# Reordering of the tail of the query projection and of the self-attention output projection across the PE, Scalar and Vector streams

A Trainium2 kernel in raw Bass, reviewed for correctness before it was run.

## The reference

~~~python
import numpy as np
import jax
import jax.numpy as jnp
def _softmax(x, axis=-1):
    return jax.nn.softmax(x, axis=axis)
def _gelu(x):
    return jax.nn.gelu(x, approximate=True)
def _silu(x):
    return jax.nn.silu(x)
def _sigmoid(x):
    return jax.nn.sigmoid(x)
def _layernorm(x, axis=-1, eps=1e-05):
    m = jnp.mean(x, axis=axis, keepdims=True)
    v = jnp.var(x, axis=axis, keepdims=True)
    return (x - m) / jnp.sqrt(v + eps)
def _scatter_add(tgt, idx, src, axis=0):
    return tgt.at[idx].add(src)
def _segment_sum(src, seg, n):
    return jax.ops.segment_sum(src, seg, n)
kernel_name = 'mk_perceiver_d1_seqx_r4_68333a'
def setup_inputs(seed: int=0):
    np.random.seed(seed)
    _w = jnp.asarray
    def _rec_inputs():
        import jax
        import jax.numpy as jnp
        _rk = jax.random.key(seed)
        x = -0.0005207 + 1.001 * jax.random.normal(jax.random.fold_in(_rk, 1), (1, 256, 1024), jnp.float32)
        _lenS = 256 - jax.random.randint(jax.random.fold_in(_rk, 7), (1,), 0, max(1, 256 // 4) + 1, jnp.int32)
        _lenS2 = 4096 - jax.random.randint(jax.random.fold_in(_rk, 8), (1,), 0, max(1, 4096 // 4) + 1, jnp.int32)
        _ctx_4096P = jax.random.normal(jax.random.fold_in(_rk, 11), (1, 16, 1024), jnp.float32)
        _ctx_4096c = jax.random.dirichlet(jax.random.fold_in(_rk, 511), 0.3 * jnp.ones((16,), jnp.float32), (1, 4096))
        _ctx_4096t = jnp.einsum('bsk,bkd->bsd', _ctx_4096c, _ctx_4096P)
        _ctx_4096t = _ctx_4096t * jax.lax.rsqrt(jnp.mean(jnp.square(_ctx_4096t)) + 1e-12) * 0.953939
        ctx_4096 = -0.00010331 + 0.999899 * (_ctx_4096t + 0.3 * jax.random.normal(jax.random.fold_in(_rk, 611), (1, 4096, 1024), jnp.float32))
        return (x, ctx_4096)
    x, ctx_4096 = _rec_inputs()
    def _L0_xattn_setup():
        import jax, jax.numpy as jnp
        import numpy as np
        HEADS = 32
        KV_HEADS = 8
        HEAD_DIM = 128
        EPS = 1e-06
        def rms_norm(x, w):
            var = jnp.mean(jnp.square(x.astype(jnp.float32)), axis=-1, keepdims=True)
            return (x.astype(jnp.float32) * jax.lax.rsqrt(var + EPS)).astype(x.dtype) * w
        key = jax.random.key(seed)
        ks = jax.random.split(key, 6)
        bsz, n_lat, seq, hidden = (8, 64, 1024, 1024)
        return {'latents': jax.random.normal(ks[0], (bsz, n_lat, hidden), jnp.float32), 'context': jax.random.normal(ks[1], (bsz, seq, hidden), jnp.float32), 'Wq': jax.random.normal(ks[2], (hidden, HEADS * HEAD_DIM), jnp.float32) * 0.02, 'Wk': jax.random.normal(ks[3], (hidden, KV_HEADS * HEAD_DIM), jnp.float32) * 0.02, 'Wv': jax.random.normal(ks[4], (hidden, KV_HEADS * HEAD_DIM), jnp.float32) * 0.02, 'Wo': jax.random.normal(ks[5], (HEADS * HEAD_DIM, hidden), jnp.float32) * 0.02, 'q_norm_w': jnp.ones((HEAD_DIM,), jnp.float32), 'k_norm_w': jnp.ones((HEAD_DIM,), jnp.float32)}
    _L0_xattn_all = _L0_xattn_setup()
    _L0_xattn_in = {k: v for k, v in _L0_xattn_all.items() if k in ('Wq', 'Wk', 'Wv', 'Wo', 'q_norm_w', 'k_norm_w')}
    del _L0_xattn_all
    def _L0_attn_setup():
        import jax, jax.numpy as jnp
        import numpy as np
        DIM = 1024
        N_HEADS = 32
        N_KV_HEADS = 8
        HEAD_DIM = DIM // N_HEADS
        N_REP = N_HEADS // N_KV_HEADS
        THETA = 10000.0
        B, S = (4, 256)
        def _rope_cos_sin(seq_len):
            freqs = 1.0 / THETA ** (jnp.arange(0, HEAD_DIM, 2, dtype=jnp.float32) / HEAD_DIM)
            t = jnp.arange(seq_len, dtype=jnp.float32)
            ang = jnp.outer(t, freqs)
            return (jnp.cos(ang), jnp.sin(ang))
        def _apply_rope(x, cos, sin):
            xr = x[..., 0::2]
            xi = x[..., 1::2]
            c = cos[None, :, None, :]
            s = sin[None, :, None, :]
            out_r = xr * c - xi * s
            out_i = xr * s + xi * c
            return jnp.stack([out_r, out_i], axis=-1).reshape(x.shape)
        key = jax.random.key(seed)
        ks = jax.random.split(key, 5)
        sc = 1.0 / np.sqrt(DIM).astype(np.float32)
        x = jax.random.normal(ks[0], (B, S, DIM), jnp.float32)
        wq = jax.random.normal(ks[1], (DIM, N_HEADS * HEAD_DIM), jnp.float32) * sc
        wk = jax.random.normal(ks[2], (DIM, N_KV_HEADS * HEAD_DIM), jnp.float32) * sc
        wv = jax.random.normal(ks[3], (DIM, N_KV_HEADS * HEAD_DIM), jnp.float32) * sc
        wo = jax.random.normal(ks[4], (N_HEADS * HEAD_DIM, DIM), jnp.float32) * sc
        return {'x': x, 'wq': wq, 'wk': wk, 'wv': wv, 'wo': wo}
    _L0_attn_all = _L0_attn_setup()
    _L0_attn_in = {k: v for k, v in _L0_attn_all.items() if k in ('wq', 'wk', 'wv', 'wo')}
    del _L0_attn_all
    def _L0_ffn_setup():
        import jax, jax.numpy as jnp
        import numpy as np
        B, T, D_IN, D_OUT = (8, 512, 1024, 1024)
        N_LORAS, RANK = (16, 32)
        SCALING = 1.0
        key = jax.random.key(seed)
        ks = jax.random.split(key, 8)
        std = 1.0 / D_IN ** 0.5
        x = jax.random.normal(ks[0], (B, T, D_IN), dtype=jnp.float32)
        idx = jax.random.randint(ks[1], (B,), 0, N_LORAS)
        gate = jax.nn.one_hot(idx, N_LORAS, dtype=jnp.float32)
        kernel = jax.random.normal(ks[2], (D_IN, D_OUT), dtype=jnp.float32) * std
        bias = jnp.zeros((D_OUT,), dtype=jnp.float32)
        lora_A = jax.random.normal(ks[3], (N_LORAS, RANK, D_IN), dtype=jnp.float32) * std
        lora_B = jax.random.normal(ks[4], (N_LORAS, D_OUT, RANK), dtype=jnp.float32) * 0.01
        lora_A_shared = jax.random.normal(ks[5], (RANK, D_IN), dtype=jnp.float32) * std
        lora_B_shared = jax.random.normal(ks[6], (D_OUT, RANK), dtype=jnp.float32) * 0.01
        return {'x': x, 'gate': gate, 'kernel': kernel, 'bias': bias, 'lora_A': lora_A, 'lora_B': lora_B, 'lora_A_shared': lora_A_shared, 'lora_B_shared': lora_B_shared}
    _L0_ffn_all = _L0_ffn_setup()
    _L0_ffn_in = {k: v for k, v in _L0_ffn_all.items() if k in ('gate', 'kernel', 'bias', 'lora_A', 'lora_B', 'lora_A_shared', 'lora_B_shared')}
    del _L0_ffn_all
    return {'x': x, 'ctx_4096': ctx_4096, 'L0_xattn_Wq': _L0_xattn_in['Wq'], 'L0_xattn_Wk': _L0_xattn_in['Wk'], 'L0_xattn_Wv': _L0_xattn_in['Wv'], 'L0_xattn_Wo': _L0_xattn_in['Wo'], 'L0_xattn_q_norm_w': _L0_xattn_in['q_norm_w'], 'L0_xattn_k_norm_w': _L0_xattn_in['k_norm_w'], 'L0_attn_wq': _L0_attn_in['wq'], 'L0_attn_wk': _L0_attn_in['wk'], 'L0_attn_wv': _L0_attn_in['wv'], 'L0_attn_wo': _L0_attn_in['wo'], 'L0_ffn_gate': _L0_ffn_in['gate'], 'L0_ffn_kernel': _L0_ffn_in['kernel'], 'L0_ffn_bias': _L0_ffn_in['bias'], 'L0_ffn_lora_A': _L0_ffn_in['lora_A'], 'L0_ffn_lora_B': _L0_ffn_in['lora_B'], 'L0_ffn_lora_A_shared': _L0_ffn_in['lora_A_shared'], 'L0_ffn_lora_B_shared': _L0_ffn_in['lora_B_shared']}
def reference(x, ctx_4096, L0_xattn_Wq, L0_xattn_Wk, L0_xattn_Wv, L0_xattn_Wo, L0_xattn_q_norm_w, L0_xattn_k_norm_w, L0_attn_wq, L0_attn_wk, L0_attn_wv, L0_attn_wo, L0_ffn_gate, L0_ffn_kernel, L0_ffn_bias, L0_ffn_lora_A, L0_ffn_lora_B, L0_ffn_lora_A_shared, L0_ffn_lora_B_shared):
    import jax
    import jax.numpy as jnp
    def _L0_xattn_ref(latents, context, Wq, Wk, Wv, Wo, q_norm_w, k_norm_w):
        import jax, jax.numpy as jnp
        import numpy as np
        HEADS = 32
        KV_HEADS = 8
        HEAD_DIM = 128
        EPS = 1e-06
        def rms_norm(x, w):
            var = jnp.mean(jnp.square(x.astype(jnp.float32)), axis=-1, keepdims=True)
            return (x.astype(jnp.float32) * jax.lax.rsqrt(var + EPS)).astype(x.dtype) * w
        bsz, q_len, hidden = latents.shape
        kv = jnp.concatenate([context, latents], axis=1)
        kv_len = kv.shape[1]
        groups = HEADS // KV_HEADS
        q = (latents @ Wq).reshape(bsz, q_len, HEADS, HEAD_DIM).transpose(0, 2, 1, 3)
        k = (kv @ Wk).reshape(bsz, kv_len, KV_HEADS, HEAD_DIM).transpose(0, 2, 1, 3)
        v = (kv @ Wv).reshape(bsz, kv_len, KV_HEADS, HEAD_DIM).transpose(0, 2, 1, 3)
        q = rms_norm(q, q_norm_w)
        k = rms_norm(k, k_norm_w)
        qg = q.reshape(bsz, KV_HEADS, groups, q_len, HEAD_DIM)
        scale = 1.0 / np.sqrt(HEAD_DIM)
        scores = jnp.einsum('bhgqd,bhkd->bhgqk', qg, k) * scale
        probs = jax.nn.softmax(scores.astype(jnp.float32), axis=-1).astype(q.dtype)
        out = jnp.einsum('bhgqk,bhkd->bhgqd', probs, v)
        out = out.reshape(bsz, HEADS, q_len, HEAD_DIM).transpose(0, 2, 1, 3)
        out = out.reshape(bsz, q_len, HEADS * HEAD_DIM)
        return out @ Wo
    def _L0_attn_ref(x, wq, wk, wv, wo):
        import jax, jax.numpy as jnp
        import numpy as np
        DIM = 1024
        N_HEADS = 32
        N_KV_HEADS = 8
        HEAD_DIM = DIM // N_HEADS
        N_REP = N_HEADS // N_KV_HEADS
        THETA = 10000.0
        B, S = (4, 256)
        def _rope_cos_sin(seq_len):
            freqs = 1.0 / THETA ** (jnp.arange(0, HEAD_DIM, 2, dtype=jnp.float32) / HEAD_DIM)
            t = jnp.arange(seq_len, dtype=jnp.float32)
            ang = jnp.outer(t, freqs)
            return (jnp.cos(ang), jnp.sin(ang))
        def _apply_rope(x, cos, sin):
            xr = x[..., 0::2]
            xi = x[..., 1::2]
            c = cos[None, :, None, :]
            s = sin[None, :, None, :]
            out_r = xr * c - xi * s
            out_i = xr * s + xi * c
            return jnp.stack([out_r, out_i], axis=-1).reshape(x.shape)
        bsz, seq_len, _ = x.shape
        q = (x @ wq).reshape(bsz, seq_len, N_HEADS, HEAD_DIM)
        k = (x @ wk).reshape(bsz, seq_len, N_KV_HEADS, HEAD_DIM)
        v = (x @ wv).reshape(bsz, seq_len, N_KV_HEADS, HEAD_DIM)
        cos, sin = _rope_cos_sin(seq_len)
        q = _apply_rope(q, cos, sin)
        k = _apply_rope(k, cos, sin)
        k = jnp.repeat(k, N_REP, axis=2)
        v = jnp.repeat(v, N_REP, axis=2)
        scores = jnp.einsum('bqhd,bkhd->bhqk', q, k) / np.float32(np.sqrt(HEAD_DIM))
        mask = jnp.triu(jnp.full((seq_len, seq_len), -jnp.inf, dtype=scores.dtype), k=1)
        scores = scores + mask
        attn = jax.nn.softmax(scores.astype(jnp.float32), axis=-1).astype(q.dtype)
        out = jnp.einsum('bhqk,bkhd->bqhd', attn, v).reshape(bsz, seq_len, N_HEADS * HEAD_DIM)
        return out @ wo
    def _L0_ffn_ref(x, gate, kernel, bias, lora_A, lora_B, lora_A_shared, lora_B_shared):
        import jax, jax.numpy as jnp
        import numpy as np
        B, T, D_IN, D_OUT = (8, 512, 1024, 1024)
        N_LORAS, RANK = (16, 32)
        SCALING = 1.0
        base_out = jnp.matmul(x, kernel) + bias
        b = gate.shape[0]
        x_flat = x.reshape(b, -1, x.shape[-1])
        A_eff = jnp.einsum('bn,nri->bri', gate, lora_A)
        B_eff = jnp.einsum('bn,nor->bor', gate, lora_B)
        Ax = jnp.einsum('bri,bti->btr', A_eff, x_flat)
        delta_flat = jnp.einsum('bor,btr->bto', B_eff, Ax)
        Ax_s = jnp.einsum('ri,bti->btr', lora_A_shared, x_flat)
        delta_flat = delta_flat + jnp.einsum('or,btr->bto', lora_B_shared, Ax_s)
        delta = delta_flat.reshape(x.shape[:-1] + (kernel.shape[-1],))
        return base_out + (SCALING * delta).astype(base_out.dtype)
    x = x + _L0_xattn_ref(_layernorm(x, axis=-1), ctx_4096, L0_xattn_Wq, L0_xattn_Wk, L0_xattn_Wv, L0_xattn_Wo, L0_xattn_q_norm_w, L0_xattn_k_norm_w)
    x = x + _L0_attn_ref(_layernorm(x, axis=-1), L0_attn_wq, L0_attn_wk, L0_attn_wv, L0_attn_wo)
    x = x + _L0_ffn_ref(_layernorm(x, axis=-1), L0_ffn_gate, L0_ffn_kernel, L0_ffn_bias, L0_ffn_lora_A, L0_ffn_lora_B, L0_ffn_lora_A_shared, L0_ffn_lora_B_shared)
    return x
_drawn_inputs = setup_inputs
def setup_inputs(seed=0):
    import zlib
    import numpy as np
    out = dict(_drawn_inputs(seed))
    spreads = {'L0_xattn_q_norm_w': (1.0, 0.6),
     'L0_xattn_k_norm_w': (1.0, 0.6),
     'L0_ffn_bias': (0.0, 0.1)}
    factors = {}
    for name, (base, spread) in spreads.items():
        noise = np.random.default_rng([zlib.crc32(name.encode()), seed]).standard_normal(out[name].shape)
        drawn = base * np.exp(spread * noise) if base else spread * noise
        out[name] = jnp.asarray(drawn.astype(out[name].dtype))
    for name, factor in factors.items():
        out[name] = (out[name] * factor).astype(out[name].dtype)
    return out
~~~

## The kernel before

This version passed the check below.

Parts that the change does not touch are left out, as marked.

~~~python
from contextlib import ExitStack
import numpy as np
import concourse.bass as bass
from concourse import mybir
F32 = mybir.dt.float32
F32R = mybir.dt.float32r
ALU = mybir.AluOpType
ACT = mybir.ActivationFunctionType
AX = mybir.AxisListType
P = 128
BANK = 512
ROWS = 256
ROW_TILES = ROWS // P
HID = 1024
HID_TILES = HID // P
CTX = 4096
CTX_TILES = CTX // P
KEYS = CTX + ROWS
KEY_TILES = KEYS // P
HEADS = 32
KV_HEADS = 8
GROUP = HEADS // KV_HEADS
DIM = 128
LN_EPS = 1e-5
RMS_EPS = 1e-6
SELF_DIM = HID // HEADS
LORAS = 16
RANK = 32
LORA_BATCH = 8
ROWS_PER_GATE = ROWS // LORA_BATCH
NEGATIVE = -1e30
PASSES = ((0, 0), (0, 1), (1, 0))
# ... lines 33 to 37 left out
class Core:
    def __init__(self, nc, stack):
        self.nc, self.stack = nc, stack
        self.psum = stack.enter_context(nc.psum_tensor("psum", [P, 8, BANK], F32))
# ... lines 42 to 45 left out
    def sbuf(self, name, shape, dtype=F32, stack=None):
        return (stack or self.stack).enter_context(self.nc.sbuf_tensor(name, shape, dtype))
    def sem(self, name):
        return self.stack.enter_context(self.nc.semaphore(name))
def layer_norm_statistics(eng, rows, stats, mv, done, to_pool):
    for t in range(ROW_TILES):
# ... lines 52 to 56 left out
        eng.tensor_scalar(mv[:, t, 2:3], mv[:, t, 1:2], LN_EPS, None, ALU.add).then_inc(to_pool, 1)
def layer_norm_tile(eng, rows, normed, stats, mv, t, done, to_pool, from_pool):
    for half in range(2):
        eng.bn_stats(stats[:, t, half, :], rows[:, t, half * BANK:(half + 1) * BANK]).then_inc(done, 1)
# ... lines 61 to 71 left out
SHARED_WORDS = 2 * KEYS + KEY_TILES * DIM + GROUP * 2 * ROWS
# ... lines 73 to 84 left out
class Projection:
    HEADS = 2
# ... lines 87 to 108 left out
    def load_outputs(self, eng, i, par):
        eng.dma_start(self.outT[:, par, :, :, :].bitcast(F32),
                      self.o_scratch[:, bass.ds((2 * i + par) * self.HEADS, self.HEADS), :, :]).then_inc(self.s_o[par], 16)
    def high(self, eng, i, par, g):
        eng.wait_ge(self.s_w[par], 16 * (i + 1))
        eng.activation(self.w_part[0][:, par, g, :], self.w_raw[:, par, g, :], ACT.Copy).then_inc(self.s_whi, 1)
    def low(self, eng, i, par, g):
        eng.wait_ge(self.s_whi, (2 * i + par) * self.HEADS + g + 1)
        eng.tensor_tensor(self.w_part[1][:, par, g, :], self.w_raw[:, par, g, :],
                          self.w_part[0][:, par, g, :].bitcast(F32), ALU.subtract).then_inc(self.s_wlo, 1)
CHUNKS = -(-KEYS // BANK)
def chunk_columns(c):
    return c * BANK, min(BANK, KEYS - c * BANK)
def project_inputs(core, a, own, shared, q_scratch, k_scratch, v_scratch):
    nc, ps = core.nc, core.psum
    KV = KV_HEADS * DIM
    T_BANK, K_BANK, V_BANK, KEYS_BANK = 0, 2, 4, 6
    LAST = CTX_TILES // 2 - 1
    LATENT = KEY_TILES // 2 - 1
    PIECES = 2 * HID_TILES
    Q_PAIRS = KV_HEADS // 2
# ... lines 130 to 181 left out
    with nc.Block() as block:
        @block.sync
        def _(eng):
            ctx = a["ctx"].rearrange("b (t p) n -> p (b t) n", p=P)
            wq = a["Wq"].rearrange("(k p) n -> p k n", p=P)
            def load(i, par):
                wait(eng, s_t, 2 * i + par - 1)
                eng.dma_start(rows[:, par, :], ctx[:, bass.ds(2 * i + par, 1), :].rearrange("p o n -> p (o n)")).then_inc(s_rows[par], 16)
            def load_weights(n):
# ... lines 191 to 272 left out
        def _(eng):
            def transposes(i, par, latent=False):
# ... lines 275 to 280 left out
                for k in range(HID_TILES):
                    mm = eng.transpose(ps[:, T_BANK + k // 4, (k % 4) * P:(k % 4 + 1) * P],
                                       rows[:, par, k * P:(k + 1) * P], core.ident[:, :])
                mm.then_inc(s_t, 1)
            def product(bank, par, w_part, ready):
                for k in range(HID_TILES):
                    if ready is not None:
                        eng.wait_ge(s_wlo, ready + k + 1)
                    for n, (s, m) in enumerate(PASSES):
                        for half in range(2):
                            mm = eng.matmul(ps[:, bank + half, :], rowsT[s][:, par, k, :],
                                            w_part[m][:, k, half * BANK:(half + 1) * BANK],
                                            start=(k == 0 and n == 0), stop=(k == HID_TILES - 1 and n == 2))
                return mm
            def products(i, par, first=False):
                t = 2 * i + par
# ... lines 297 to 312 left out
            transposes(LAST, 1)
            products(LAST, 0)
            transposes(LATENT, 0, latent=True)
            products(LAST, 1)
            transposes(LATENT, 1, latent=True)
            products(LATENT, 0)
            products(LATENT, 1)
            def q_products(i, par, between=()):
                c = 2 * i + par
                bank = (K_BANK, T_BANK)[par]
                if isinstance(i, int) and i == 0:
                    eng.wait_ge((s_krow, s_lo)[par], KEY_TILES)
                else:
                    eng.wait_ge(s_qrow, c - 1)
                for h in range(4):
                    if between and h >= 2:
                        turn_keys(between[2 * h - 4])
                        turn_keys(between[2 * h - 3])
                    eng.wait_ge(s_wlo, PIECES + 4 * c + h + 1)
                    for k in (2 * h, 2 * h + 1):
                        for t in range(ROW_TILES):
                            for n, (s, m) in enumerate(PASSES):
                                mm = eng.matmul(ps[:, bank + t, :], rowsT[s][:, t, k, :],
                                                wk_part[m][:, k, par * BANK:(par + 1) * BANK],
                                                start=(k == 0 and n == 0), stop=(k == HID_TILES - 1 and n == 2))
                mm.then_inc(s_q, 1)
            def q_transposes(i, par):
                c = 2 * i + par
                if isinstance(i, int) and c == 0:
                    eng.wait_ge(s_vrow, KEY_TILES)
                wait(eng, s_qrow, c + 1)
                wait(eng, s_qlo, c)
                for t in range(ROW_TILES):
# ... lines 346 to 348 left out
                mm.then_inc(s_qt, 1)
            def turn_keys(c):
                at, width = chunk_columns(c)
                eng.wait_ge(shared.s_kraw, 16)
# ... lines 353 to 358 left out
            q_products(0, 1)
            q_transposes(0, 0)
            with eng.Fori(1, Q_PAIRS - 1) as i:
                q_products(i, 0)
                q_transposes(i - 1, 1)
                q_products(i, 1)
                q_transposes(i, 0)
            i = Q_PAIRS - 1
            turn_keys(0)
            turn_keys(1)
            q_products(i, 0)
            turn_keys(2)
            turn_keys(3)
            q_transposes(i - 1, 1)
            q_products(i, 1, between=(4, 5, 6, 7))
            q_transposes(i, 0)
            turn_keys(CHUNKS - 1)
            q_transposes(i, 1)
        @block.scalar
        def _(eng):
            def split_weights(n):
                eng.wait_ge(s_w[n % 4], 16 * (n // 4 + 1))
                part = (wk_part, wv_part)[n // HID_TILES][0]
                eng.activation(part[:, n % HID_TILES, :], w_buffer(n), ACT.Copy).then_inc(s_whi, 1)
            def high(i, par):
                t = 2 * i + par
                wait(eng, s_t, t + 1)
                wait(eng, s_v, t - 1)
                eng.activation(rowsT[0][:, par, :, :],
                               ps[:, T_BANK:T_BANK + 2, :].rearrange("p b (k n) -> p (b k) n", n=P),
                               ACT.Copy).then_inc(s_hi, 1)
            def squares(product, count, bank, number):
                eng.wait_ge(product, count)
                wait(eng, s_sum, number)
                eng.activation(square[:, :].rearrange("p (b n) -> p b n", n=BANK), ps[:, bank:bank + 2, :],
                               ACT.Square).then_inc(s_sq, 1)
            def copy_v(i, par):
# ... lines 396 to 399 left out
            def drain(i, par):
                squares(s_k, 2 * i + par + 1, K_BANK, 2 * i + par)
                copy_v(i, par)
            high(0, 0)
            split_weights(0)
            split_weights(1)
            high(0, 1)
            for n in range(2, PIECES):
                split_weights(n)
            with eng.Fori(0, LAST) as i:
                drain(i, 0)
                high(i + 1, 0)
                drain(i, 1)
                high(i + 1, 1)
# ... lines 414 to 429 left out
            def q_squares(i, par):
                c = 2 * i + par
                squares(s_q, c + 1, (K_BANK, T_BANK)[par], KEY_TILES + c)
            def q_high(i, par):
                eng.wait_ge(s_qt, 2 * i + par + 1)
                wait(eng, s_qst[par], 32 * i)
# ... lines 436 to 449 left out
            with eng.Fori(1, Q_PAIRS - 1) as i:
                q_split(i, 0)
                q_squares(i - 1, 1)
                q_high(i - 1, 0)
                q_split(i, 1)
                q_squares(i, 0)
                q_high(i - 1, 1)
            i = Q_PAIRS - 1
            q_split(i, 0)
            high_keys(0)
            high_keys(1)
            q_squares(i - 1, 1)
            q_high(i - 1, 0)
            q_split(i, 1)
            q_squares(i, 0)
            high_keys(2)
            high_keys(3)
            q_high(i - 1, 1)
            for c in range(4, CHUNKS - 1):
                high_keys(c)
            q_squares(i, 1)
            q_high(i, 0)
            high_keys(CHUNKS - 1)
            q_high(i, 1)
        @block.vector
        def _(eng):
            def split_weights(n):
                eng.wait_ge(s_whi, n + 1)
                part = (wk_part, wv_part)[n // HID_TILES]
                eng.tensor_tensor(part[1][:, n % HID_TILES, :], w_buffer(n),
                                  part[0][:, n % HID_TILES, :].bitcast(F32), ALU.subtract).then_inc(s_wlo, 1)
            def low(i, par):
                wait(eng, s_hi, 2 * i + par + 1)
                eng.tensor_tensor(rowsT[1][:, par, :, :],
                                  ps[:, T_BANK:T_BANK + 2, :].rearrange("p b (k n) -> p (b k) n", n=P),
                                  rowsT[0][:, par, :, :].bitcast(F32), ALU.subtract).then_inc(s_lo, 1)
            def scales(number):
# ... lines 487 to 493 left out
            def norm(i, par):
                scales(2 * i + par)
                wait(eng, s_kst[par], 16 * i)
                eng.tensor_tensor(k_out[:, par, :].rearrange("p (h d) -> p h d", d=DIM),
                                  ps[:, K_BANK:K_BANK + 2, :].rearrange("p b (h d) -> p (b h) d", d=DIM),
                                  over_last(small[:, 2, :], (P, KV_HEADS, DIM)), ALU.mult).then_inc(s_krow, 1)
            low(0, 0)
            split_weights(0)
            split_weights(1)
            low(0, 1)
            for n in range(2, PIECES):
                split_weights(n)
            norm(0, 0)
            low(1, 0)
            norm(0, 1)
            low(1, 1)
# ... lines 510 to 521 left out
            eng.wait_ge(s_rstd, ROW_TILES)
            eng.wait_ge(s_t, CTX_TILES)
            for t in range(ROW_TILES):
                eng.tensor_scalar(rows[:, t, :], core.x[:, t, :], mv[:, t, 0:1], mv[:, t, 3:4],
# ... lines 526 to 537 left out
            def q_norm(i, par):
# ... lines 539 to 542 left out
                eng.tensor_tensor(rows[:, par, :].rearrange("p (h d) -> p h d", d=DIM),
                                  ps[:, bank:bank + 2, :].rearrange("p b (h d) -> p (b h) d", d=DIM),
                                  over_last(small[:, 2, :], (P, KV_HEADS, DIM)), ALU.mult).then_inc(s_qrow, 1)
            def q_low(i, par):
                eng.wait_ge(s_qhi, 2 * i + par + 1)
                for t in range(ROW_TILES):
# ... lines 549 to 562 left out
            with eng.Fori(1, Q_PAIRS - 1) as i:
                q_split(i, 0)
                q_norm(i - 1, 1)
                q_low(i - 1, 0)
                q_split(i, 1)
                q_norm(i, 0)
                q_low(i - 1, 1)
            i = Q_PAIRS - 1
            q_split(i, 0)
            low_keys(0)
            low_keys(1)
            q_norm(i - 1, 1)
            q_low(i - 1, 0)
            q_split(i, 1)
            q_norm(i, 0)
            low_keys(2)
            low_keys(3)
            q_low(i - 1, 1)
            for c in range(4, CHUNKS - 1):
                low_keys(c)
            q_norm(i, 1)
            q_low(i, 0)
            low_keys(CHUNKS - 1)
            q_low(i, 1)
def cross_attention(core, shared, out, own, q_scratch, k_scratch, v_scratch, o_scratch):
    nc, ps = core.nc, core.psum
    STEPS = KEY_TILES // 2
    UNITS = 2 * CHUNKS
    S_BANK, T_BANK, O_BANK, AUX = 0, 3, 5, 7
    QK_AT = [(2 * s, 2 * s + 1) if s < 4 else (s + 4,) if s < 12 else (16, 17) if s == 12 else () for s in range(STEPS)]
    TURN_AT = {1: 0, 2: 1, 3: 2, 4: 3, 6: 4, 8: 5, 10: 6, 12: 7, 13: 8}
    SPLIT_AT = {5: (0, 0), 6: (0, 1), 7: (1, 0), 8: (1, 1), 11: (2, 0), 12: (2, 1), 14: (3, 0), 15: (3, 1)}
    PRODUCT_AT = {7: (0, 0), 9: (0, 1), 11: (1, 0), 13: (1, 1)}
    EARLY_EXP = {13: (0,), 14: (1,), 15: (2, 3), 16: (4,)}
    LATE_EXP = {s: (s + 5,) for s in range(UNITS - 5)}
    SUM_AT, SPREAD_AT = 13, 15
    keysT, k_raw, queries = shared.keysT, shared.k_raw, shared.queries
# ... lines 600 to 640 left out
    def norm_output(eng, j, m):
        G = 4 * j + m
# ... lines 643 to 647 left out
    def split_output(eng, j, m):
        G = 4 * j + m
# ... lines 650 to 660 left out
    with nc.Block() as block:
        @block.sync
        def _(eng):
# ... lines 664 to 705 left out
            def project_outputs(c):
                wait(eng, out.s_mm, c - 1)
                for n in range(2):
                    eng.wait_ge(s_ost[n], 16 * (c + 1))
# ... lines 710 to 736 left out
        def _(eng):
            def turn_keys(j, c):
                at, width = chunk_columns(c)
                if c == 0:
# ... lines 741 to 783 left out
            def spread_sums(j, m):
                G = 4 * j + m
# ... lines 786 to 789 left out
                eng.matmul(ps[:, AUX, 0:ROWS], core.ones[:, :], diag[:, :, :].rearrange("p t n -> p (t n)"),
                           start=True, stop=True).then_inc(s_bc, 1)
            def project(c, g):
                if (c, g) == (0, 0):
                    eng.wait_ge(s_se, UNITS * HEADS)
# ... lines 795 to 799 left out
                if g == out.HEADS - 1:
                    mm.then_inc(out.s_mm, 1)
            for n in range(UNITS):
                unit(0, 0, n)
# ... lines 804 to 825 left out
        def _(eng):
# ... lines 827 to 856 left out
            def body(j):
                for m in range(GROUP):
                    more = not (final(j) and m == GROUP - 1)
                    j1, m1 = (j, m + 1) if m < GROUP - 1 else (j + 1, 0)
                    for p in range(STEPS):
# ... lines 862 to 872 left out
                        if m == GROUP - 1 and final(j) and p in SPLIT_AT:
                            c, g = SPLIT_AT[p]
                            wait(eng, out.s_mm, c - 1)
                            out.high(eng, c // 2, c % 2, g)
                        if p == SPREAD_AT:
# ... lines 878 to 880 left out
        def _(eng):
# ... lines 882 to 886 left out
            def drain_unit(j, m, n):
                at, width = chunk_columns(n // 2)
                r, c = n % 2, n // 2
                G = 4 * j + m
# ... lines 891 to 898 left out
            def maximum(j, m):
                G = 4 * j + m
# ... lines 901 to 910 left out
            def invert_sums(j, m):
                G = 4 * j + m
# ... lines 913 to 952 left out
ADAPTER_WORDS = ROW_TILES * (HID + 2 * 6 + 4) + HID + HID_TILES * RANK + 2 * HID_TILES * BANK
# ... lines 954 to 975 left out
class SelfBuffers:
    QKV = HID + 2 * KV_HEADS * SELF_DIM
    QK = HID + KV_HEADS * SELF_DIM
    TURNED = HID // (GROUP * SELF_DIM)
    def __init__(self, core, stack):
        QK, QKV, TURNED = self.QK, self.QKV, self.TURNED
# ... lines 982 to 1007 left out
    BESIDE = HID_TILES - 2
    def load_piece(self, eng, a, k):
        wait(eng, self.s_wlo, k)
        KV = KV_HEADS * SELF_DIM
# ... lines 1012 to 1022 left out
def project_attention(core, a, shared, out, own, norm_output, split_output, store):
    nc, ps = core.nc, core.psum
    LAST_HEAD = KV_HEADS - 1, GROUP - 1
    PAIRS = HEADS // out.HEADS // 2
    s_mm = out.s_mm
    s_xd = core.sem("p_x_sums")
    with nc.Block() as block:
        @block.sync
        def _(eng):
            def load(i, par):
                c = 2 * i + par
                eng.wait_ge(out.s_wlo, out.HEADS * (c - 1))
                out.load_weights(eng, i, par)
                eng.wait_ge(s_mm, c - 1)
                for n in range(2):
                    eng.wait_ge(shared.s_ost[n], 16 * (c + 1))
# ... lines 1039 to 1053 left out
        def _(eng):
            def products(i, par):
                c = 2 * i + par
                eng.wait_ge(out.s_o[par], 16 * (i + 1))
                for g in range(out.HEADS):
                    eng.wait_ge(out.s_wlo, out.HEADS * c + g + 1)
                    for t in range(ROW_TILES):
                        mm = out.product(eng, ps, par, t, g, False, False)
                mm.then_inc(s_mm, 1)
            with eng.Fori(1, PAIRS - 1) as i:
                products(i, 0)
                products(i, 1)
            for t in range(ROW_TILES):
                for par in range(2):
                    eng.wait_ge(out.s_o[par], 16 * PAIRS)
                    for g in range(out.HEADS):
                        eng.wait_ge(out.s_wlo, out.HEADS * (2 * PAIRS - 2 + par) + g + 1)
                        mm = out.product(eng, ps, par, t, g, False, par == 1 and g == out.HEADS - 1)
                mm.then_inc(s_mm, 1)
        @block.gpsimd
        def _(eng):
# ... lines 1075 to 1077 left out
        def _(eng):
            def split(i, par):
                eng.wait_ge(s_mm, 2 * i + par - 1)
                for g in range(out.HEADS):
                    out.high(eng, i, par, g)
# ... lines 1083 to 1090 left out
        def _(eng):
# ... lines 1092 to 1102 left out
            for t in range(ROW_TILES):
                eng.wait_ge(s_mm, 2 * PAIRS - 1 + t)
                eng.tensor_tensor(core.x[:, t, :].rearrange("p (b n) -> p b n", n=BANK),
                                  ps[:, out.banks(t), :],
# ... lines 1107 to 1110 left out
def self_attention(core, a, own, adapters):
    nc, ps = core.nc, core.psum
    QKV, QK = own.QKV, own.QK
    STEPS = ROW_TILES * KV_HEADS
    SCALE = float(1.0 / np.sqrt(SELF_DIM))
    HALF = SELF_DIM // 2
# ... lines 1117 to 1149 left out
    SECOND_AT = (2, 3, 4, 5)
    with nc.Block() as block:
# ... lines 1152 to 1173 left out
        def _(eng):
            def turn_rows(src, t, bank, step=1):
                for k in range(HID_TILES):
                    mm = eng.transpose(ps[:, bank + step * (k // 4), (k % 4) * P:(k % 4 + 1) * P],
                                       src[:, t, k * P:(k + 1) * P], core.ident[:, :])
                return mm
            def turn_normed(t):
                eng.wait_ge(s_ln, 4 * (t + 1))
                wait(eng, s_lo, t)
                turn_rows(normed, t, 6).then_inc(s_t, 1)
            copies = k_copies[:, :, :, :, :].rearrange("p t j g d -> p t (j g d)")
            def turn_first(n):
                if n == 0:
                    eng.wait_ge(s_rope, 1)
                    turn_rows(qk, 0, 3, 4).then_inc(s_qt, 1)
                else:
                    eng.wait_ge(s_kc, 1)
                    eng.wait_ge(s_rp, 4)
                    eng.wait_ge(s_v, 1)
                    turn_rows(copies, 0, 0).then_inc(s_qt, 1)
            turn_normed(0)
            for t in range(ROW_TILES):
                eng.wait_ge(s_lo, t + 1)
                for k in range(HID_TILES):
# ... lines 1198 to 1203 left out
                    for n, (s, m) in enumerate(PASSES):
                        for b in range(QKV // BANK):
                            mm = eng.matmul(ps[:, 4 * t + b, :], xT[s][:, k, t * P:(t + 1) * P],
                                            w_part[m][:, k, b * BANK:(b + 1) * BANK],
                                            start=(k == 0 and n == 0), stop=(k == HID_TILES - 1 and n == 2))
                mm.then_inc(s_mm, 1)
            def turn_second(n):
                if n == 0:
# ... lines 1212 to 1222 left out
            def score(x):
                t, j = x // KV_HEADS, x % KV_HEADS
                wait(eng, s_masked, x)
                for r in range(GROUP):
                    at = slice(r * SELF_DIM, (r + 1) * SELF_DIM)
# ... lines 1228 to 1236 left out
                                           scores[:, x % 3, r, k * P:(k + 1) * P], core.ident[:, :])
                mm.then_inc(s_pt, 1)
            def weigh(x):
                t, j = x // KV_HEADS, x % KV_HEADS
                eng.wait_ge(s_pa, x + 1)
                wait(eng, s_out, x - 1)
                for r in range(GROUP):
                    for k in range(t + 1):
                        mm = eng.matmul(ps[r * SELF_DIM:(r + 1) * SELF_DIM, 6 + x % 2, 0:P],
                                        v[:, k, j * SELF_DIM:(j + 1) * SELF_DIM],
                                        probsT[:, x % 2, k, r * P:(r + 1) * P], start=(k == 0), stop=(k == t))
                mm.then_inc(s_pv, 1)
            def turn_out(x):
                eng.wait_ge(s_oc, x + 1)
                eng.transpose(ps[:, 6 + x % 2, P:2 * P], own.stepT[:, x % 2, :], core.ident[:, :]).then_inc(s_ot, 1)
            def project(t, bank):
                eng.wait_ge(s_lo, ROW_TILES + t + 1)
                for k in range(HID_TILES):
                    if (t, k) == (0, HID_TILES // 2):
                        eng.wait_ge(s_out, STEPS)
                        turn_rows(normed, 1, 4).then_inc(s_t, 1)
                    eng.wait_ge(s_wlo, k + 1)
                    for n, (s, m) in enumerate(PASSES):
                        for half in range(2):
                            mm = eng.matmul(ps[:, bank + half, :], xT[s][:, k, t * P:(t + 1) * P],
                                            w_part[m][:, k, half * BANK:(half + 1) * BANK],
                                            start=(k == 0 and n == 0), stop=(k == HID_TILES - 1 and n == 2))
                mm.then_inc(s_mm, 1)
            eng.wait_ge(s_qta, 1)
            eng.wait_ge(s_kta, 1)
            score(0)
            score(1)
            eng.wait_ge(s_rp, 8)
            eng.wait_ge(s_v, ROW_TILES)
            for x in range(STEPS):
                if x in SECOND_AT:
                    turn_second(SECOND_AT.index(x))
                if x + 2 == KV_HEADS:
                    eng.wait_ge(s_qta, 3)
                    eng.wait_ge(s_kta, 3)
                if x + 2 < STEPS:
                    score(x + 2)
                turn_probs(x)
                if x > 0:
                    weigh(x - 1)
                if x > 1:
                    turn_out(x - 2)
            eng.wait_ge(s_out, KV_HEADS)
            eng.wait_ge(s_masked, STEPS)
            turn_rows(normed, 0, 0).then_inc(s_t, 1)
            weigh(STEPS - 1)
            turn_out(STEPS - 2)
            turn_out(STEPS - 1)
            project(0, 2)
            project(1, 6)
        @block.scalar
        def _(eng):
            def split(k):
                eng.wait_ge(s_w[k % 2], 16 * (k // 2 + 1))
                eng.activation(w_part[0][:, k, 0:HID], w_raw[:, k % 2, 0:HID], ACT.Copy).then_inc(s_whi, 1)
            def high(t, count, bank):
                eng.wait_ge(s_t, count)
                eng.activation(xT[0][:, :, t * P:(t + 1) * P],
                               ps[:, bank:bank + 2, :].rearrange("p b (k n) -> p (b k) n", n=P),
                               ACT.Copy).then_inc(s_hi, 1)
            def copy_keys(t):
                eng.wait_ge(s_rope, t + 1)
                eng.activation(k_copies[:, t, :, :, :],
                               qk[:, t, HID:QK].rearrange("p (j d) -> p j d", d=SELF_DIM).unsqueeze(2)
                               .broadcast_to([P, KV_HEADS, GROUP, SELF_DIM]), ACT.Copy).then_inc(s_kc, 1)
            for t in range(ROW_TILES):
                high(t, t + 1, 6)
                own.high_piece(eng, own.BESIDE + t)
            for t in range(ROW_TILES):
                eng.wait_ge(s_mm, t + 1)
                eng.activation(v[:, t, :], ps[:, 4 * t + 2, QK - 2 * BANK:BANK], ACT.Copy).then_inc(s_v, 1)
                if t == 0:
                    copy_keys(0)
                    eng.wait_ge(s_qt, 1)
                    for half, bank in enumerate((3, 7)):
                        ins = eng.activation(qT[:, GROUP * half:GROUP * (half + 1), 0:P],
                                             ps[:, bank, :].rearrange("p (k n) -> p k n", n=P), ACT.Copy)
                    ins.then_inc(s_qta, 1)
            def exponential(x):
# ... lines 1321 to 1325 left out
                ins.then_inc(s_exp, 1)
            def copy_out(x):
                eng.wait_ge(s_pv, x + 1)
                wait(eng, s_ot, x - 1)
                eng.activation(own.stepT[:, x % 2, :], ps[:, 6 + x % 2, 0:P], ACT.Copy).then_inc(s_oc, 1)
            exponential(0)
            for x in range(STEPS):
                if x + 1 < STEPS:
                    exponential(x + 1)
                eng.wait_ge(s_pt, x + 1)
                wait(eng, s_pv, x - 1)
                tiles = x // KV_HEADS + 1
                eng.activation(probsT[:, x % 2, 0:tiles, :], ps[:, 4:4 + tiles, :], ACT.Copy).then_inc(s_pa, 1)
                if x > 0:
                    copy_out(x - 1)
                if x == SECOND_AT[0]:
                    copy_keys(1)
                if x + 1 in SECOND_AT[:2]:
                    half = SECOND_AT.index(x + 1)
                    eng.wait_ge(s_qt, 3 + half)
                    eng.activation(qT[:, GROUP * half:GROUP * (half + 1), P:ROWS],
                                   ps[:, 5, :].rearrange("p (k n) -> p k n", n=P), ACT.Copy).then_inc(s_qta, 1)
                if x % 2:
                    split(x // 2)
            high(0, ROW_TILES + 1, 0)
            copy_out(STEPS - 1)
            high(1, ROW_TILES + 2, 4)
        @block.vector
        def _(eng):
            def split(k):
                eng.wait_ge(s_whi, k + 1)
                eng.tensor_tensor(w_part[1][:, k, 0:HID], w_raw[:, k % 2, 0:HID],
                                  w_part[0][:, k, 0:HID].bitcast(F32), ALU.subtract).then_inc(s_wlo, 1)
            def low(t, count, bank):
                eng.wait_ge(s_hi, count)
                eng.tensor_tensor(xT[1][:, :, t * P:(t + 1) * P],
                                  ps[:, bank:bank + 2, :].rearrange("p b (k n) -> p (b k) n", n=P),
                                  xT[0][:, :, t * P:(t + 1) * P].bitcast(F32), ALU.subtract).then_inc(s_lo, 1)
            for t in range(ROW_TILES):
                low(t, t + 1, 6)
                if t == 0:
                    layer_norm_tile(eng, core.x, normed, stats, mv, 1, s_ln, s_var, s_rstd)
                own.low_piece(eng, own.BESIDE + t)
            eng.wait_ge(own.s_x, 32)
            for t in range(ROW_TILES):
                eng.wait_ge(s_mm, t + 1)
                rows = ps[:, 4 * t:4 * t + 3, :].rearrange("p b n -> p (b n)")[:, 0:QK]
                pair = rows.rearrange("p (h n two) -> p h n two", n=HALF, two=2)
# ... lines 1374 to 1382 left out
            def maximum(x):
# ... lines 1384 to 1388 left out
                eng.tensor_tensor(scores[:, x % 3, :, w - P:w], ps[:, 0:GROUP, w - P:w],
                                  mask[:, :].unsqueeze(1).broadcast_to([P, GROUP, P]), ALU.add).then_inc(s_masked, 1)
                eng.wait_ge(s_masked, x + 1)
                eng.tensor_reduce(small[:, x, 0, :], scores[:, x % 3, :, 0:w], AX.X, ALU.max).then_inc(s_mx, 1)
                eng.wait_ge(s_mx, x + 1)
                eng.tensor_scalar(small[:, x, 1, :], small[:, x, 0, :], -SCALE, None, ALU.mult).then_inc(s_nm, 1)
            def norm(x):
# ... lines 1396 to 1399 left out
                eng.wait_ge(s_ot, x + 1)
                eng.tensor_tensor(normed[:, t, j * P:(j + 1) * P].rearrange("p (g d) -> p g d", d=SELF_DIM),
                                  ps[:, 6 + x % 2, P:2 * P].rearrange("p (g d) -> p g d", d=SELF_DIM),
                                  over_last(small[:, x, 3, :], (P, GROUP, SELF_DIM)), ALU.mult).then_inc(s_out, 1)
            maximum(0)
            maximum(1)
            for x in range(STEPS):
                if x in SECOND_AT[2:]:
                    half = SECOND_AT.index(x) - 2
                    eng.wait_ge(s_qt, 5 + half)
                    eng.tensor_copy(kT[:, GROUP * half:GROUP * (half + 1), P:ROWS],
                                    ps[:, 5, :].rearrange("p (k n) -> p k n", n=P)).then_inc(s_kta, 1)
                if x + 2 < STEPS:
                    maximum(x + 2)
                if x > 1:
                    norm(x - 2)
                if x % 2:
                    split(x // 2)
            low(0, ROW_TILES + 1, 0)
            norm(STEPS - 2)
            norm(STEPS - 1)
            low(1, ROW_TILES + 2, 4)
            for t in range(ROW_TILES):
                eng.wait_ge(s_mm, ROW_TILES + t + 1)
                eng.tensor_tensor(core.x[:, t, :].rearrange("p (b n) -> p b n", n=BANK),
                                  ps[:, 2 + 4 * t:4 + 4 * t, :],
                                  core.x[:, t, :].rearrange("p (b n) -> p b n", n=BANK), ALU.add).then_inc(s_xd, 1)
                if t == 0:
                    eng.wait_ge(s_xd, 1)
                    layer_norm_tile(eng, core.x, adapters.normed, adapters.stats, adapters.mv, 0,
                                    adapters.s_ln, adapters.s_var, adapters.s_rstd)
def feed_forward(core, a, adapters, own, out):
    nc, ps = core.nc, core.psum
    NR = LORAS * RANK
    A_TILES = NR // P
    raw, a_shared, b_shared, s_a, s_b = adapters.raw, adapters.a_shared, adapters.b_shared, adapters.s_a, adapters.s_b
    normed, stats, mv = adapters.normed, adapters.stats, adapters.mv
    s_ln, s_var, s_rstd = adapters.s_ln, adapters.s_var, adapters.s_rstd
    aT = [core.sbuf(f"f_aT_part{n}", [P, HID_TILES, NR + RANK], F32R, stack=own) for n in range(2)]
# ... lines 1439 to 1448 left out
    s_w = [core.sem(f"f_w_loaded{n}") for n in range(2)]
    s_t = core.sem("f_adapters_turned")
    s_hi = core.sem("f_adapters_hi")
    s_lo = core.sem("f_adapters_lo")
# ... lines 1453 to 1480 left out
    A_FILLS = HID_TILES + 1
    AX = [[(bank, 0, NR // 2), (bank + 1, NR // 2, NR // 2 + RANK)] for bank in (6, 0)]
    FILL_BANKS = (2, 3, 4, 5)
    EARLY_FILLS = len(FILL_BANKS)
    LATE_SPLITS = ([("adapter", n) for n in range(EARLY_FILLS, len(fills) - HID_TILES // 2)]
# ... lines 1486 to 1492 left out
    with nc.Block() as block:
        @block.sync
        def _(eng):
# ... lines 1496 to 1500 left out
            for h in range(2):
                eng.wait_ge(s_t, (A_FILLS, len(fills))[h])
                eng.dma_start(raw[h][:, :, :], a["kernel"].rearrange("(k p) n -> p k n", p=P)[:, :, h * BANK:(h + 1) * BANK]).then_inc(s_w[h], 16)
            for h in range(2):
                for t in range(ROW_TILES):
                    eng.wait_ge(s_sum, ROW_TILES * h + t + 1)
                    eng.dma_start(out[0, t * P:(t + 1) * P, h * BANK:(h + 1) * BANK],
                                  normed[:, t, h * BANK:(h + 1) * BANK]).then_inc(s_out, 16)
            eng.wait_ge(s_out, 32 * ROW_TILES)
        @block.gpsimd
        def _(eng):
# ... lines 1512 to 1517 left out
        def _(eng):
            def turn_adapter(n):
# ... lines 1520 to 1525 left out
                for src, at, cols in moves:
                    rows = RANK if src.shape[0] == RANK else P
                    mm = eng.transpose(ps[0:parts, fill_bank(n), at:at + (cols if parts == P else P)], src,
                                       core.ident[0:rows, 0:rows])
                mm.then_inc(s_t, 1)
            def turn_rows(t):
                eng.wait_ge(s_ln, 4 * (t + 1))
                wait(eng, s_xlo, t)
# ... lines 1534 to 1554 left out
            def base(h):
                for k in range(HID_TILES):
                    eng.wait_ge(s_wlo, HID_TILES * h + k + 1)
                    for t in range(ROW_TILES):
                        for n, (s, m) in enumerate(PASSES):
                            mm = eng.matmul(ps[:, 2 + 2 * t + h, :], xT[s][:, k, halves(t)], w_part[m][:, k, :],
                                            start=(k == 0 and n == 0), stop=False)
                    mm.then_inc(s_mm, 1)
            def delta(h):
                for t in range(ROW_TILES):
# ... lines 1565 to 1585 left out
        def _(eng):
            def high_adapter(n):
                which, moves, parts, width, dest = fills[n]
                eng.wait_ge(s_t, n + 1)
                eng.activation(dest[0], ps[0:parts, fill_bank(n), 0:width], ACT.Copy).then_inc(s_hi, 1)
            def high_rows(t):
# ... lines 1592 to 1595 left out
            def high_kernel(h, k):
                if k == 0:
                    eng.wait_ge(s_w[h], 16)
                if h == 1:
                    eng.wait_ge(s_mm, k + 1)
                eng.activation(w_part[0][:, k, :], raw[h][:, k, :], ACT.Copy).then_inc(s_whi, 1)
            high_rows(0)
# ... lines 1603 to 1662 left out
def perceiver_layer(nc, a, out):
    with ExitStack() as stack:
        core = Core(nc, stack)
        def scratch(name, shape):
            return nc.dram_tensor(name, shape, F32, kind="Internal").ap()
# ... lines 1668 to 1689 left out
_NAMES = {
# ... lines 1691 to 1707 left out
def kernel(**inputs):
# ... lines 1709 to 1713 left out
    for short, array in given.items():
        arrays[f"in_{short}"] = array
        aps[short] = nc.dram_tensor(f"in_{short}", array.shape, mybir.dt.from_np(array.dtype), kind="ExternalInput").ap()
    out = nc.dram_tensor("out_x", (1, ROWS, HID), F32, kind="ExternalOutput").ap()
# ... lines 1718 to 1721 left out
~~~

## The change

The change fills PE waits at two block tails. In the query projection, key chunks 4 to 7 are turned one weight piece earlier, and the transposes of the second-to-last query chunk go inside the last product, so their Scalar and Vector splits run before the last squares and norm. In self-attention, row tile 0 of the normalised output is turned and split during step `STEPS - 2`. Its output projection is then cut into ranges of pieces that fill the gaps around the last `weigh` and `turn_out` calls.

~~~diff
--- before.py
+++ after.py
@@ -324,11 +324,13 @@
                     eng.wait_ge((s_krow, s_lo)[par], KEY_TILES)
                 else:
                     eng.wait_ge(s_qrow, c - 1)
                 for h in range(4):
-                    if between and h >= 2:
-                        turn_keys(between[2 * h - 4])
-                        turn_keys(between[2 * h - 3])
+                    if between and h in (1, 2):
+                        turn_keys(between[2 * h - 2])
+                        turn_keys(between[2 * h - 1])
+                    if between and h == 3:
+                        q_transposes(i, 0)
                     eng.wait_ge(s_wlo, PIECES + 4 * c + h + 1)
                     for k in (2 * h, 2 * h + 1):
                         for t in range(ROW_TILES):
                             for n, (s, m) in enumerate(PASSES):
@@ -370,9 +372,8 @@
             turn_keys(2)
             turn_keys(3)
             q_transposes(i - 1, 1)
             q_products(i, 1, between=(4, 5, 6, 7))
-            q_transposes(i, 0)
             turn_keys(CHUNKS - 1)
             q_transposes(i, 1)
         @block.scalar
         def _(eng):
@@ -466,10 +467,10 @@
             high_keys(3)
             q_high(i - 1, 1)
             for c in range(4, CHUNKS - 1):
                 high_keys(c)
+            q_high(i, 0)
             q_squares(i, 1)
-            q_high(i, 0)
             high_keys(CHUNKS - 1)
             q_high(i, 1)
         @block.vector
         def _(eng):
@@ -579,10 +580,10 @@
             low_keys(3)
             q_low(i - 1, 1)
             for c in range(4, CHUNKS - 1):
                 low_keys(c)
+            q_low(i, 0)
             q_norm(i, 1)
-            q_low(i, 0)
             low_keys(CHUNKS - 1)
             q_low(i, 1)
 def cross_attention(core, shared, out, own, q_scratch, k_scratch, v_scratch, o_scratch):
     nc, ps = core.nc, core.psum
@@ -1248,21 +1249,18 @@
                 mm.then_inc(s_pv, 1)
             def turn_out(x):
                 eng.wait_ge(s_oc, x + 1)
                 eng.transpose(ps[:, 6 + x % 2, P:2 * P], own.stepT[:, x % 2, :], core.ident[:, :]).then_inc(s_ot, 1)
-            def project(t, bank):
+            def project(t, bank, pieces):
                 eng.wait_ge(s_lo, ROW_TILES + t + 1)
-                for k in range(HID_TILES):
-                    if (t, k) == (0, HID_TILES // 2):
-                        eng.wait_ge(s_out, STEPS)
-                        turn_rows(normed, 1, 4).then_inc(s_t, 1)
+                for k in pieces:
                     eng.wait_ge(s_wlo, k + 1)
                     for n, (s, m) in enumerate(PASSES):
                         for half in range(2):
                             mm = eng.matmul(ps[:, bank + half, :], xT[s][:, k, t * P:(t + 1) * P],
                                             w_part[m][:, k, half * BANK:(half + 1) * BANK],
                                             start=(k == 0 and n == 0), stop=(k == HID_TILES - 1 and n == 2))
-                mm.then_inc(s_mm, 1)
+                return mm
             eng.wait_ge(s_qta, 1)
             eng.wait_ge(s_kta, 1)
             score(0)
             score(1)
@@ -1275,21 +1273,27 @@
                     eng.wait_ge(s_qta, 3)
                     eng.wait_ge(s_kta, 3)
                 if x + 2 < STEPS:
                     score(x + 2)
+                if x == STEPS - 2:
+                    eng.wait_ge(s_out, KV_HEADS)
+                    eng.wait_ge(s_masked, STEPS)
+                    turn_rows(normed, 0, 0).then_inc(s_t, 1)
                 turn_probs(x)
                 if x > 0:
                     weigh(x - 1)
                 if x > 1:
                     turn_out(x - 2)
-            eng.wait_ge(s_out, KV_HEADS)
-            eng.wait_ge(s_masked, STEPS)
-            turn_rows(normed, 0, 0).then_inc(s_t, 1)
+            project(0, 2, range(0, 2))
             weigh(STEPS - 1)
             turn_out(STEPS - 2)
+            project(0, 2, range(2, 3))
             turn_out(STEPS - 1)
-            project(0, 2)
-            project(1, 6)
+            project(0, 2, range(3, 5))
+            eng.wait_ge(s_out, STEPS)
+            turn_rows(normed, 1, 4).then_inc(s_t, 1)
+            project(0, 2, range(5, HID_TILES)).then_inc(s_mm, 1)
+            project(1, 6, range(HID_TILES)).then_inc(s_mm, 1)
         @block.scalar
         def _(eng):
             def split(k):
                 eng.wait_ge(s_w[k % 2], 16 * (k // 2 + 1))
@@ -1337,8 +1341,10 @@
                 tiles = x // KV_HEADS + 1
                 eng.activation(probsT[:, x % 2, 0:tiles, :], ps[:, 4:4 + tiles, :], ACT.Copy).then_inc(s_pa, 1)
                 if x > 0:
                     copy_out(x - 1)
+                if x == STEPS - 2:
+                    high(0, ROW_TILES + 1, 0)
                 if x == SECOND_AT[0]:
                     copy_keys(1)
                 if x + 1 in SECOND_AT[:2]:
                     half = SECOND_AT.index(x + 1)
@@ -1346,9 +1352,8 @@
                     eng.activation(qT[:, GROUP * half:GROUP * (half + 1), P:ROWS],
                                    ps[:, 5, :].rearrange("p (k n) -> p k n", n=P), ACT.Copy).then_inc(s_qta, 1)
                 if x % 2:
                     split(x // 2)
-            high(0, ROW_TILES + 1, 0)
             copy_out(STEPS - 1)
             high(1, ROW_TILES + 2, 4)
         @block.vector
         def _(eng):
@@ -1412,11 +1417,12 @@
                 if x + 2 < STEPS:
                     maximum(x + 2)
                 if x > 1:
                     norm(x - 2)
+                if x == STEPS - 2:
+                    low(0, ROW_TILES + 1, 0)
                 if x % 2:
                     split(x // 2)
-            low(0, ROW_TILES + 1, 0)
             norm(STEPS - 2)
             norm(STEPS - 1)
             low(1, ROW_TILES + 2, 4)
             for t in range(ROW_TILES):
~~~

## The check

The check is the build for the chip, then a run in the instruction-level simulator with its race detector on. The run must end, and the outputs must be finite and agree with the reference within bounds. The ways it can end:

A. it passes
B. a data race: two accesses to the same memory (SBUF, PSUM or DRAM) that nothing orders, a PSUM bank conflict among them
C. a semaphore race: a wait that different increments can meet, or an increment or clear that is not ordered with a wait and can change what the wait sees
D. deadlock or hang: instructions wait on each other for ever, whether the build finds the cycle, the simulator stops, or the run times out
E. NaN or inf turns up in an output or on the way
F. wrong values: finite, but they differ from the reference by more than the check allows
G. a read of memory that was never written or still holds another tile's data, or an access out of bounds
H. the build refuses the kernel: no space, an operand or instruction that the hardware rules do not allow, or a check of the builder such as low-precision accumulation
I. the chip stops the program with an error

## The review, before the run

**Query tail: order of the engines.** Let c = 2i with i = 3.
- PE now runs, inside `q_products(3, 1)`: h=0, keys 4 and 5, h=1, keys 6 and 7, h=2, `q_transposes(3, 0)`, h=3. Then come key chunk 8 and `q_transposes(3, 1)`.
- The indices `between[2 * h - 2]` and `between[2 * h - 1]` give 0,1 at h=1 and 2,3 at h=2. Each chunk is turned once and in order.
- The moved transposes wait for `s_qrow` ≥ 7, which is `q_norm(3, 0)`. They also wait for `s_qlo` ≥ 6, which is `q_low(2, 1)`. On Vector both precede `low_keys(4)`, and neither needs anything later on PE.
- Scalar's `q_high(i, 0)` now precedes `q_squares(i, 1)`, and Vector's `q_low(i, 0)` precedes `q_norm(i, 1)`. This matches PE, where `s_qt` = 7 now comes before the last `s_q`. Leaving the old order on either engine would also have been live, only slower. No cycle exists.

**Query tail: banks.**
- The open product is in banks 0 and 1 (`T_BANK`). The transposes appear to use the V banks 4 and 5, since the first one waits for `s_vrow`. Keys use the banks from 6.
- Writing other banks inside an open accumulation group was already done by `turn_keys`.
- `mm` in `q_products` is its own local, so `s_q` still rides on the last matmul.
- `q_transposes` is defined later in the same scope, but before the only call with `between` set.

**Self-attention, PE at x = 14.** There is no `score(16)`.
- The waits `s_out` ≥ 8 and `s_masked` ≥ 16 are met by `norm(7)` (Vector x=9) and `maximum(15)` (Vector x=13). Those need `turn_out(7)` and `score(15)`, both issued by PE before x=14.
- Banks 0 and 1 are free once `s_masked` is 16. Nothing later in the block writes them, so `high(0, 3, 0)` and `low(0, 3, 0)` read stable data.

**Cycle hunt around the early split.**
- Scalar x=14 needs `turn_probs(14)`, `weigh(13)` and `s_t` = 3, all in PE x=14.
- Vector x=14 needs `turn_out(12)`, which waits for `copy_out(12)` from Scalar x=13. Vector then needs `s_hi` = 3 from Scalar x=14.
- PE's `project(0, 2, range(0, 2))` needs `s_lo` = 3, which Vector gives at x=14.
- `weigh(15)` needs `s_pa` = 16 and `s_out` ≥ 14. `norm(13)` follows the low split on Vector and needs only `turn_out(13)` from PE x=15.
- `turn_out(15)` needs `copy_out(15)`, which needs `weigh(15)`. All of this moves forward.

**Banks 2 and 3 for `project(0, ...)`.** The last scores there were consumed at `s_masked` = 16, which PE has already waited for. `start` is set only at k=0 and `stop` only at k=7. The interleaved `weigh`, `turn_out` and `turn_rows` write banks 6/7 and 4/5. The PSUM page limits `first_mm` clearing to the bank written, so the partial sums survive.

**Banks 4 and 5 for `turn_rows(normed, 1, 4)`.** Their last reader is the `probsT` copy for x=15, and `weigh(15)` waited for its `s_pa`. The input rows are covered by `eng.wait_ge(s_out, STEPS)`.

**Banks 6 and 7 for `project(1, 6, ...)`.** `norm(14)` and `norm(15)` are complete at the same wait.

**SBUF.** `xT` tile 0 was last read by the first QKV product, and both writers have passed `s_mm`. `normed[:, 0]` is final after `norm(7)`. Weight pieces stay guarded by `s_wlo` ≥ k+1.

**Counts.** `s_t`, `s_hi` and `s_lo` reach 3 then 4 in the old order. `s_mm` gets one increment from `range(5, HID_TILES)` and one from `project(1, ...)`, giving 3 and 4 for the residual adds. The ranges 0–1, 2, 3–4, 5–7 cover all eight pieces once. The arithmetic is unchanged.

**Least trust.** `s_t`, `s_hi` and `s_lo` now reach 3 while the attention loop still runs. If a DMA queue or Pool in the omitted lines took one of these as "loop finished", it would start early. No visible line does so.

Chances: A 91%, B 3%, C 1%, D 3%, E 0.5%, F 1%, G 0.3%, H 0.1%, I 0.1%.
Forecast: A

## The result

The version passed the check.

## Why

The pass rests on two things. Every moved wait names work that its producer issues without needing the waiter's later code. Every moved PSUM write lands in banks that the waits have freed, as far as the printed lines show.

**Normalised row tile 0 at x = 14.**
- PE waits on `eng.wait_ge(s_out, KV_HEADS)` and `eng.wait_ge(s_masked, STEPS)`.
- Count 8 of `s_out` is `norm(7)`, which Vector runs at x = 9. Count 16 of `s_masked` is `maximum(15)`, which Vector runs at x = 13.
- `maximum(15)` reads what `score(15)` wrote, and PE issues that at x = 13, earlier in its own order.
- When the wait is met, Vector has read the last scores out of banks 0 to 3. Banks 0 and 1 are then free for `turn_rows(normed, 0, 0)`, and banks 2 and 3 for `project(0, 2, ...)`.
- The same block at x = 12 would hang: PE would wait for `maximum(15)`, while `score(15)` stands one trip later in PE's code (not run).
- Without the `s_masked` wait, the transposes could overwrite scores that Vector still has to read (not run).

**The early projection pieces.**
- In PE order, `project(0, 2, range(0, 2))` stands before `weigh(STEPS - 1)` and `turn_out(STEPS - 2)`. It waits for `s_lo` = 3.
- Scalar's `high(0, ROW_TILES + 1, 0)` at x = 14 stands before `copy_out(STEPS - 1)`. Vector's `low(0, ROW_TILES + 1, 0)` stands before `norm(STEPS - 2)`.
- Those two orders keep the wait reachable. With `norm(STEPS - 2)` ahead of `low`, Vector would wait for `turn_out(14)`, which PE reaches only after the pieces that wait for `low` (not run).
- `copy_out(STEPS - 1)` ahead of `high` closes the same cycle through `weigh(15)` (not run).

**The split accumulation group.**
- The ranges 0–1, 2, 3–4 and 5–7 cover all eight pieces once. `start` holds only at k = 0 and `stop` only at k = 7.
- Between the ranges, PE writes banks 6, 7, 4 and 5 only. The Trainium skill's page "PSUM — Partial Sum Buffer" states that the first matmul of a group clears written-bits only in the bank it writes. The partial sums in banks 2 and 3 therefore survive.
- A filler that started a group in bank 2 or 3 over the same partitions would lose them (not run).

**Banks 4 to 7 at the end.** `turn_rows(normed, 1, 4)` follows `weigh(15)`, which waited for `s_pa` = 16, so the last `probsT` copy has left banks 4 and 5. `eng.wait_ge(s_out, STEPS)` frees banks 6 and 7 for `project(1, 6, ...)`.

**Increments.** `s_mm` rides on the last range and on `project(1, ...)` only, so the residual adds still see 3 and 4. An increment on every range would have released them on unfinished sums (not run).

**The query tail.**
- `q_transposes(i, 0)` with i = 3 waits for `s_qrow` = 7 and `s_qlo` = 6. Vector produces both before `low_keys(4)`.
- The old call after `q_products` is deleted. Had it stayed, `s_qt` would have reached 8 before `q_transposes(i, 1)` and released `q_high(i, 1)` early (not run).
- The indices `2 * h - 2` and `2 * h - 1` over h = 1, 2 give chunks 4 to 7, in the order of `for c in range(4, CHUNKS - 1)`.

**Not settled.** The banks that `q_transposes` writes and the waits that guard the key banks are in left-out lines. Only the pass speaks for them. Nothing shown measures whether the change saves time.

## On a chip

No chip run is shown, so real engine timing and the PE's precision on the `F32R` parts stay open. The bank-local clearing that the split accumulation group relies on is reported as measured on trn2 by the Trainium skill's page "PSUM — Partial Sum Buffer"; the orderings rest on semaphores and on each engine's program order in the code.

## The review in hindsight

The forecast was right. The deciding steps were the part on PE at x = 14 and the cycle hunt after it. Together they placed `norm(7)`, `maximum(15)`, `copy_out(12)`, `weigh(13)` and the low split on their trips, and traced those waits to the code that feeds them. The bank accounting for 0/1, 2/3, 4/5 and 6/7 answered the PSUM part of the data-race question in self-attention, from the counts of `s_masked`, `s_pa` and `s_out`.

Two steps were thinner. "All of this moves forward" did not name the two orders that matter most: `high` before `copy_out(STEPS - 1)` and `low` before `norm(STEPS - 2)`. The visible diff shows both, and reversing either would have closed a cycle. The banks of the query transposes were inferred from the `s_vrow` wait and marked as apparent, which is fair, since those lines are left out.

The doubt kept for last, another queue reading `s_t`, `s_hi` or `s_lo` as "loop finished", caused no failure in this run.

## What to carry to other kernels

When work is pulled forward into a loop or into an open product, write out each engine's order around the new place, and check that no producer stands behind an instruction that needs the waiter's later code. Check that filler work between the pieces of one accumulation group writes other PSUM banks, or other 32-partition quadrants of the same bank, that start and stop still occur once for each bank, and that the completion increments still release each reader, and only after the pieces it needs. When a call is moved, confirm that the old call is gone, because a second increment can release later waits early.
